# A change to a kernel

A Trainium2 kernel in raw Bass. Each change is traced through the code before it is run; then its result is given, and at the end why.

## The inputs

From the reference program:

~~~python
kernel_name = 'mk_gnn_preln_d2_gnn_r8_3ab9ff'
~~~

The reference program's inputs, by name, type and shape:

~~~text
x: float32 [12500, 64]
src: int32 [400000]
dst: int32 [400000]
edge_attr_64: float32 [400000, 64]
edge_weight: float32 [400000]
L0_gnn_W: float32 [64, 64]
L0_gnn_b: float32 [64]
L1_gnn_global_attr: float32 [512, 64]
L1_gnn_W1: float32 [192, 64]
L1_gnn_b1: float32 [64]
L1_gnn_W2: float32 [64, 64]
L1_gnn_b2: float32 [64]
L1_gnn_W3: float32 [64, 64]
L1_gnn_b3: float32 [64]
L1_gnn_g1: float32 [64]
L1_gnn_bt1: float32 [64]
L1_gnn_g2: float32 [64]
L1_gnn_bt2: float32 [64]
L1_gnn_g3: float32 [64]
L1_gnn_bt3: float32 [64]
~~~

## The kernel

This version passes the check below. Parts that the changes do not touch are left out, as marked.

~~~python
import concourse.bass as bass
from concourse import mybir
from contextlib import ExitStack
N = 12500
E = 400000
D = 64
P = 128
B = -(-N // P)
LAST = N - (B - 1) * P
NPAD = B * P
W = D + 1
T = 25
TT = E // P
CS = TT // T
ST = 5
KS = T // ST
KB = ST * B
UB = 5
# ... lines 19 to 25 stand in the diff
HC = HV * HT
TG = 17
CA = 61
# ... lines 29 to 33 left out
KEY = SPAN * B
KH = KEY // 2
RA = TA * SPAN
# ... lines 37 to 43 stand in the diff
NU = -(-E // UNIT)
NL = 27
LR = 6
PPC = 9
NP = 2 * NL * PPC + LR
PR = 6
ON_ACT = (1, 4, 6, 9, 11, 14, 16)
MADE = [sum((j in ON_ACT) == (n in ON_ACT) for j in range(1, n + 1)) for n in range(2 * PPC + 1)]
NG = 7
GB = B // NG
# ... lines 54 to 65 left out
def gnn_kernel(nc, x, src, dst, ea, ew, w0, b0, gattr, w1, b1, w2, b2, w3, b3, g1, bt1, g2, bt2, g3, bt3, out):
    f32, bf16, f16, i32 = mybir.dt.float32, mybir.dt.bfloat16, mybir.dt.float16, mybir.dt.int32
    ALU, ACT, AX = mybir.AluOpType, mybir.ActivationFunctionType, mybir.AxisListType
    ds = bass.ds
# ... lines 70 to 84 left out
    with ctx:
        def sb(name, shape, dt=f32):
            return ctx.enter_context(nc.sbuf_tensor(name, shape, dt))
        def sem(name):
            return ctx.enter_context(nc.semaphore(name))
        VT = sb("VT", [P, (B + 1) * P])
        AT = sb("AT", [P, (B + 1) * P])
        Hs = sb("Hs", [P, B * D])
        S1 = sb("S1", [P, HP // 2 + 1 + UB * T * W])
        A = VT[:, 0:B * RA]
# ... lines 95 to 97 left out
        DB = (HU + HV) * HG // 2
        dst_all = AT[0:CA, DB:DB + P * TG].bitcast(i32)
        dst_rest = AT[0:NB, DB + P * TG:DB + P * TG + P * TA].bitcast(i32)
        EB = HP // 2 + 1
        hi_b = S1[:, 0:EB].bitcast(bf16)[:, 0:HP]
        src_i = S1[:, EB + 3 * T * W:EB + 3 * T * W + TT].bitcast(i32)
        es = S1[:, EB:EB + UB * T * W].rearrange("p (q t w) -> p q t w", q=UB, t=T)
# ... lines 105 to 107 left out
        ld = S1[:, LB:LB + LR * UT * W].rearrange("p (q t w) -> p q t w", q=LR, t=UT)
        poh = Hs[:, 0:PR * UNIT].rearrange("p (q n) -> p q n", q=PR)
        xgat = S1[:, 0:T * D]
# ... lines 111 to 117 stand in the diff
        hi_i = VT[:, DB:DB + TT].bitcast(i32)
        v_b = VT[:, DB + TT:DB + TT + HP // 2 + 1].bitcast(bf16)[:, 0:HP]
        zrow = VT[0:NU * P - E // UT, 12100:12100 + UT * W]
        orow = VT[0:1, 11000:11000 + (B + 1) * ST]
        c1 = VT[0:B, 0:NP]
        c2 = VT[0:B, 1000:1000 + NP]
        Rl = AT[:, 0:COLS]
        sq_s = AT[:, COLS:2 * COLS]
        o_rows = VT[:, 0:2 * GC].rearrange("p (q n) -> p q n", q=2)
# ... lines 127 to 129 left out
        hg1, xc1, sq1, hT1 = pair_bufs(VT[:, 3200:3200 + 8 * GC])
        hg2, xc2, sq2, hT2 = pair_bufs(S1[:, 0:8 * GC])
        csum = sb("csum", [HR, HV * ST])
        sel_u = sb("sel_u", [HR, HU])
        row_u = sb("row_u", [P, 2])
        cntT = sb("cntT", [HV * ST, HU])
        tot_u = sb("tot_u", [HU, 2])
        off_u = sb("off_u", [HU, HV * ST])
        pick = sb("pick", [HU, HU, 2])
        nrow = sb("nrow", [1, B])
# ... lines 140 to 150 stand in the diff
        gew = sb("gew", [P, 2, T])
        drel = sb("drel", [P, T])
        prel = sb("prel", [P, 2, UT])
        iota_i = sb("iota_i", [P, P], i32)
        iota_f = sb("iota_f", [P, P])
        iota_b = sb("iota_b", [P, P], bf16)
        mod_i = sb("mod_i", [P, P], i32)
        pid_i = sb("pid_i", [P, 1], i32)
        pid_f = sb("pid_f", [P, 1])
        pmod_i = sb("pmod_i", [P, 1], i32)
        pmod_f = sb("pmod_f", [P, 1])
        ident = sb("ident", [P, P])
# ... lines 163 to 169 stand in the diff
        stf = sb("stf", [B, 8])
        bases2 = sb("bases2", [P, NP])
        beta_i = sb("beta_i", [1, NP], i32)
        tau_i = sb("tau_i", [1, NP], i32)
        mm_i = sb("mm_i", [P, 2], i32)
        mm_f = sb("mm_f", [P, 2])
        tmm_i = sb("tmm_i", [NB, 2, TA], i32)
        tmm_f = sb("tmm_f", [NB, 2, TA])
        bmm_i = sb("bmm_i", [NB, 2], i32)
# ... lines 179 to 181 left out
        base_w = sb("base_w", [P, 2], i32)
        bases = sb("bases", [P, 2 * RB])
        bases_i = sb("bases_i", [1, 2 * RB], i32)
# ... lines 185 to 188 left out
        cnt_s = sb("cnt_s", [P, B])
# ... lines 190 to 203 left out
        iota_k = sb("iota_k", [P, KEY], f16)
        rown = sb("rown", [P, BI])
# ... lines 206 to 210 left out
        iotak_i = S1[:, EB:EB + KEY].bitcast(i32)
        iotar_i = S1[:, EB + 700:EB + 700 + KB].bitcast(i32)
        iotap_i = S1[:, EB + 1200:EB + 1200 + NP].bitcast(i32)
        node_i = S1[:, EB + 1700:EB + 1700 + B].bitcast(i32)
        tio_i = S1[0:TB, EB + 1800:EB + 1800 + RA].bitcast(i32)
        slot_i = S1[:, EB + 2000:EB + 2000 + RA].bitcast(i32)
        slot_f = S1[:, EB + 2200:EB + 2200 + RA]
        slot_m = S1[:, EB + 2400:EB + 2400 + RA]
        mod_f = S1[:, EB + 2600:EB + 2600 + P]
        rt_i = S1[:, EB + 2800:EB + 2800 + 2 * HR].rearrange("p (k n) -> p k n", k=2).bitcast(i32)
# ... lines 221 to 228 stand in the diff
        gcol = sb("gcol", [D, 1])
        brow = sb("brow", [P, D])
# ... lines 231 to 244 left out
        rank_ps = [bank(4, KB), bank(7, KB)]
# ... lines 246 to 258 left out
        row_ps = bank(4, (B + 1) * ST, 2)
# ... lines 260 to 288 left out
        s_rb = sem("row_bases_product")
        s_ou = sem("row_offsets_ready")
# ... lines 291 to 304 stand in the diff
        s_col = sem("payload_column_ready")
        s_es = [sem(f"edge_rows_loaded_{q}") for q in range(UB)]
        s_sc = [sem(f"edge_rows_scattered_{q}") for q in range(UB)]
# ... lines 308 to 350 left out
        s_rc = sem("reciprocals_ready")
        s_rs = sem("reciprocals_stored")
# ... lines 353 to 374 left out
        s_b1 = sem("first_bias_ready")
        s_y = sem("normed_ready")
# ... lines 377 to 383 stand in the diff
            def load_rows(c, q):
                sp.dma_start(src_c[:, q, :], src_v[:, ds(c * T, T)]).then_inc(s_es[q], 16)
                sp.dma_start(es[:, q, :, 0:D],
                             ea_v[:, ds(c * T * D, T * D)].rearrange("p (t d) -> p t d", d=D)).then_inc(s_es[q], 16)
            def load_x(to):
                sp.dma_start(to[:, 0:(B - 1) * D].rearrange("p (b d) -> p b d", d=D),
                             x[0:(B - 1) * P, :].rearrange("(b p) d -> p b d", p=P)).then_inc(s_in, 16)
                sp.dma_start(to[0:LAST, (B - 1) * D:B * D], x[(B - 1) * P:N, :]).then_inc(s_in, 16)
            def load_batches(g, b, nb):
                sp.wait_ge(s_ak, g)
                for n in range(3):
                    a = tile_v[n][ds(b * TA, nb * TA), :]
                    sp.dma_start(arow_i[0:nb * TA, n, :], a.bitcast(i32) if n == 2 else a).then_inc(s_al, 16)
            def load_chunk(c, q):
                for to, a in zip((gsrc_i, gdst_i, gew), chunk_of):
                    sp.dma_start(to[:, q, 0:TG], a[ds(c * P, P), :]).then_inc(s_gm[q], 16)
            def refill(c, q, rounds):
                sp.wait_ge(s_sc[q], 16 * T * rounds)
# ... lines 402 to 417 left out
            sp.dma_start(brow[:, :], b0.rearrange("(o d) -> o d", o=1).broadcast_to([P, D])).then_inc(s_w, 16)
            load_chunk(0, 0)
            load_chunk(1, 1)
            for n in range(3):
                a = tile_v[n][0:TA, :]
                sp.dma_start(arow_i[0:TA, n, :], a.bitcast(i32) if n == 2 else a).then_inc(s_al, 16)
# ... lines 424 to 429 left out
            for i in range(NG):
# ... lines 431 to 435 left out
                if i == 1:
# ... lines 437 to 441 left out
                    with nc.allow_non_contiguous_dma(reason="one row for all partitions"):
                        sp.dma_start(bases[:, :], base_d.rearrange("(o c) f -> o (c f)", o=1).broadcast_to([P, 2 * RB])).then_inc(s_bl, 16)
# ... lines 444 to 452 left out
            for q in range(UB):
                sp.wait_ge(s_sc[q], 16 * T * (NI + 2))
            def load_unit(p, q):
                r = sp.value_load(tau_i[0:1, ds(p, 1)], min_val=0, max_val=(NU - 1) * P)
                sp.dma_start(ld[:, q, :, :].rearrange("p t w -> p (t w)"), units_v[ds(r, P), :]).then_inc(s_ld[q], 16)
# ... lines 458 to 472 left out
            def load_reciprocals(h):
                with nc.allow_non_contiguous_dma(reason="one row for 64 partitions"):
                    sp.dma_start(Hs[0:D, :], rec_d[:, h * COLS:(h + 1) * COLS].broadcast_to([D, COLS])).then_inc(s_rl, 16)
            for c in range(2 * NL + 2, CA):
                next_chunk(c, c % 2)
                if c == 2 * NL + 3:
                    sp.wait_ge(s_vt, 1)
                    sp.dma_start(cnt_d, VT[D:W, 0:NPAD]).then_inc(s_cs, 16)
                    sp.wait_ge(s_cs, 16)
                    sp.dma_start(cnt_s[:, :], cnt_d.rearrange("o (p f) -> (o p) f", p=P)).then_inc(s_cl, 16)
                if c == 2 * NL + 4:
                    sp.wait_ge(s_rc, 1)
# ... lines 485 to 494 left out
            with sp.If(extra > 0), sp.Fori(0, extra) as i:
                sp.wait_ge(s_fok, i + 1)
                for to, a in zip((gsrc_i, gdst_i, gew), all_v):
                    sp.dma_start(to[:, 0, :], a[ds(i * P, P), :]).then_inc(s_fl, 16)
# ... lines 499 to 504 left out
            sp.dma_start(out[(B - 1) * P:N, :], o_rows[0:LAST, (NG - 1) % 2, GC - D:GC]).then_inc(s_out[(NG - 1) % 2], 16)
# ... lines 506 to 508 left out
        def _(pool):
# ... lines 510 to 521 left out
            def scatter(c, q):
                pool.wait_ge(s_pos, c + 1)
                pool.wait_ge(s_col, c + 1)
                pool.sem_inc(s_pace, 1)
                for t in range(T):
                    pool.indirect_dma_start(
                        out=sorted_d, out_offset=bass.IndirectOffsetOnAxis(ap=sidx[:, q, t:t + 1], axis=0),
                        in_=es[:, q, t, :], in_offset=None).then_inc(s_sc[q], 16)
# ... lines 530 to 536 left out
                        in_offset=bass.IndirectOffsetOnAxis(ap=gsrc_i[:, q, t:t + 1], axis=0)).then_inc(s_g[q], 16)
            with pool.Fori(0, NI + 2) as i:
                for q in range(UB):
# ... lines 540 to 545 stand in the diff
                gather(2 * i, 0, i + 1)
                gather(2 * i + 1, 1, i + 1)
            gather(CA - 1, 0, CA // 2 + 1)
            pool.wait_ge(s_wa, CA + 2)
            extra = pool.value_load(nf_i[0:1, 0:1], min_val=0, max_val=CS)
            with pool.If(extra > 0), pool.Fori(0, extra) as i:
                pool.wait_ge(s_fl, 48 * i + 48)
                pool.sem_inc(s_pace, 1)
                for t in range(T):
# ... lines 555 to 558 left out
        def _(act):
            act.wait_ge(s_const, 1)
            def column(c, q, rounds):
                act.wait_ge(s_es[q], 32 * rounds)
                nc.scalar.activation(es[:, q, :, D], src_c[:, q, :], ACT.Identity, bias=ones[:, 0:1]).then_inc(s_col, 1)
# ... lines 564 to 566 left out
            def deviation(n, q):
                act.wait_ge(s_var, n + 1)
                nc.scalar.activation(ln_r[:, q, :], ln_v[:, q, :], ACT.Sqrt, bias=eps_t[:, :], scale=1.0 / D).then_inc(s_std, 1)
# ... lines 570 to 584 stand in the diff
                    column(UB + i - 1, i - 1, 2)
            def tile_weights(b, k):
                for h in range(2):
                    act.wait_ge(s_ap, 2 * (TA * b + k) + h + 5)
                    nc.scalar.copy(A_out[:, h * (B // 2):(h + 1) * (B // 2), k * SPAN:(k + 1) * SPAN],
                                   A_ps[(2 * k + h) % 3].rearrange("p (h d) -> p h d", d=SPAN)).then_inc(s_ke, 1)
            def batch_rows(b):
                act.wait_ge(s_Hd, b + 1)
                nc.scalar.copy(MT_sb[:, :], MT_all).then_inc(s_MT, 1)
            def batch_columns(b):
                act.wait_ge(s_Mp, b + 1)
                nc.scalar.copy(M_sb[0:RA, :], M_ps).then_inc(s_Ms, 1)
            def tiles(b, before):
                batch_rows(before)
                for k in range(TA):
                    tile_weights(b, k)
                    if k == 2:
                        batch_columns(before)
            for k in range(TA):
                tile_weights(0, k)
# ... lines 605 to 610 stand in the diff
            def weigh(c, q, rounds):
                act.wait_ge(s_gm[q], 48 * rounds)
                act.wait_ge(s_g[q], 16 * TG * rounds)
                for t in range(TG):
                    rows = gat[:, q, t * D:(t + 1) * D]
                    last = nc.scalar.activation(rows, rows, ACT.Copy, scale=gew[:, q, t:t + 1])
                last.then_inc(s_mw, 1)
            def pair(p, j, rounds):
                q = j % LR
                act.wait_ge(s_ld[q], 16 * rounds)
                nc.scalar.activation(nprel[:, MADE[j] % 2, :], ld[:, q, :, D], ACT.Identity, bias=bases2[:, ds(p, 1)], scale=-1.0)
# ... lines 622 to 627 left out
                nc.scalar.activation(poh[:, j % PR, :], poh[:, j % PR, :], ACT.Relu, bias=ones[:, 0:1],
                                     scale=-1.0).then_inc(s_oha, 1)
# ... lines 630 to 655 left out
            for n in range(3):
                if n:
                    act.wait_ge(s_wr, n)
                    for i in range(NG):
                        for h in range(2):
                            act.wait_ge(s_z, 2 * NG * n + 2 * i + h + 1)
# ... lines 662 to 664 left out
                nc.scalar.activation(sq_s[:, 0:COLS - BAD], Rl[:, 0:COLS - BAD], ACT.Square, bias=st[:, 2:3],
                                     accum_out=st[:, 3:4])
                nc.scalar.activation(sq_s[0:D, COLS - BAD:COLS], Rl[0:D, COLS - BAD:COLS], ACT.Square,
                                     bias=st[0:D, 2:3], accum_out=st[0:D, 4:5]).then_inc(s_dev, 1)
                act.wait_ge(s_vs, n + 1)
                nc.scalar.activation(st[:, 7:8], st[:, 6:7], ACT.Sqrt, bias=eps_t[:, :], scale=1.0 / N).then_inc(s_sd, 1)
        @block.vector
        def _(dve):
            V = nc.vector
            def fence():
                V.drain()
# ... lines 676 to 680 left out
            V.memset(Wo[:, :], 0.0)
            V.memset(st[:, :], 0.0)
            V.memset(base_f[:, :], 0.0)
# ... lines 684 to 691 stand in the diff
            V.tensor_copy(iota_b[:, :], iota_i[:, :])
            V.tensor_copy(iota_r[:, :], iotar_i)
            V.tensor_copy(iota_k[:, :], iotak_i)
# ... lines 695 to 698 left out
            V.memset(hi_b[:, TT:HP], -1.0)
            V.memset(v_b[:, TT:HP], -1.0)
            V.tensor_copy(node_f[:, :], node_i)
            V.tensor_copy(pid_f[:, :], pid_i[:, :])
            V.tensor_copy(slot_f, slot_i)
            V.tensor_single_scalar(mod_i[:, :], iota_i[:, :], D - 1, ALU.bitwise_and)
            V.tensor_single_scalar(pmod_i[:, :], pid_i[:, :], D - 1, ALU.bitwise_and)
            V.tensor_scalar(pj_i[:, :], pid_i[:, :], 57, None, ALU.mult)
            fence()
            V.tensor_single_scalar(pj_i[:, :], pj_i[:, :], 10, ALU.arith_shift_right)
# ... lines 709 to 711 left out
            V.scalar_tensor_tensor(out=pj_f[:, 1:2], in0=pj_f[:, 0:1], scalar=-float(TA), in1=pid_f[:, :],
                                   op0=ALU.mult, op1=ALU.add)
            V.tensor_scalar(batch_of[:, :], iota_f[0:TB, 0:BI], pj_f[0:TB, 0:1], None, ALU.is_equal)
            fence()
            V.tensor_copy(mod_f, mod_i[:, :])
            V.tensor_copy(pmod_f[:, :], pmod_i[:, :])
# ... lines 718 to 724 stand in the diff
            V.tensor_copy(pick[:, :, :], ident[0:HU, 0:HU].unsqueeze(2).broadcast_to([HU, HU, 2]))
            V.tensor_tensor(rt_f, rt_f, slot_m[:, 0:HR].unsqueeze(1).broadcast_to([P, 2, HR]), ALU.mult)
            fence()
            V.tensor_reduce(row_u[:, :], rt_f, AX.X, ALU.add)
            fence()
            V.tensor_scalar(cmask, ct_i[0:HR, :], row_u[0:HR, 1:2], None, ALU.is_equal)
            V.tensor_scalar(sel_u[:, :], iota_f[0:HR, 1:HU + 1], row_u[0:HR, 0:1], None, ALU.is_equal)
# ... lines 732 to 738 stand in the diff
            V.tensor_reduce(slot_of[:, :], slot_m, AX.X, ALU.add)
            V.drain().then_inc(s_const, 1)
# ... lines 741 to 743 left out
            V.drain().then_inc(s_wp, 2)
            V.drain().then_inc(s_wa, 2)
# ... lines 746 to 778 stand in the diff
            fence()
            V.tensor_copy(v_b[:, 0:TT], v_i)
            V.drain().then_inc(s_vb, 1)
            dve.wait_ge(s_hb, 1)
            for i in range(HS):
                t0, t1 = i * HG, min(HP, (i + 1) * HG)
                n = (t1 - t0) // HT
                hi_g = hi_b[:, t0:t1].rearrange("p (g t) -> p g t", t=HT)
                v_g = v_b[:, t0:t1].rearrange("p (g t) -> p g t", t=HT)
                if i >= 2:
                    dve.wait_ge(s_hp, i - 1)
                for u in range(1, HU):
                    V.tensor_scalar(hots_u[i % 2][:, 0:n, u, :], hi_g, HV * u - 0.5, None, ALU.is_ge)
# ... lines 792 to 798 stand in the diff
            V.tensor_reduce(csum[:, :].rearrange("p (v s) -> p v s", s=ST),
                            cmul.rearrange("p (v r s) -> p v s r", v=HV, s=ST), AX.X, ALU.add).then_inc(s_cs2, 1)
# ... lines 801 to 804 left out
            dve.wait_ge(s_rb, 1)
            V.tensor_copy(tot_u[:, 1:2], rb_ps)
# ... lines 807 to 827 stand in the diff
            V.tensor_reduce(mm_i[0:CA, 1:2], dst_all, AX.X, ALU.max)
            V.tensor_reduce(tmm_i[:, 0, :], tiles_b, AX.X, ALU.min)
# ... lines 830 to 837 left out
            V.tensor_tensor(tmm_f[:, 1, :], tmm_f[:, 1, :], tmm_f[:, 0, :], ALU.subtract)
            V.tensor_copy(base_f[0:CA, 0:1], mm_f[0:CA, 0:1])
            V.tensor_tensor(mm_f[0:CA, 1:2], mm_f[0:CA, 1:2], mm_f[0:CA, 0:1], ALU.subtract)
# ... lines 841 to 854 left out
            def mean_and_centre(xg, xc):
# ... lines 856 to 859 left out
                V.tensor_tensor(by_block(xc), by_block(xg), ln_m[:, :].unsqueeze(2).broadcast_to([P, GB, D]),
                                ALU.subtract).then_inc(s_xc, 1)
            def normalise(n, q, xc, sq, hg):
                dve.wait_ge(s_sq, n + 1)
                V.tensor_reduce(ln_v[:, q, :], by_block(sq), AX.X, ALU.add).then_inc(s_var, 1)
# ... lines 865 to 867 left out
                V.scalar_tensor_tensor(out=by_block(hg), in0=by_block(xc), scalar=0.0,
                                       in1=ln_q[:, :].unsqueeze(2).broadcast_to([P, GB, D]),
                                       op0=ALU.max, op1=ALU.mult).then_inc(s_h, 1)
            def table_rows(i):
                dve.wait_ge(s_Hp, i + 1)
                V.tensor_tensor(by_block(Hs[:, i * GC:(i + 1) * GC]), by_block(V_all),
                                brow[:, :].unsqueeze(1).broadcast_to([P, GB, D]), ALU.add).then_inc(s_Hs, 1)
            dve.wait_ge(s_in, 32)
            dve.wait_ge(s_w, 16 * 33)
            mean_and_centre(X1[:, 0:GC], xc1[:, 0, :])
# ... lines 878 to 885 stand in the diff
            table_rows(NG - 1)
            starts = orow[:, :].rearrange("p (b s) -> p b s", s=ST)[:, :, 0]
            V.tensor_tensor(nrow[:, :], starts[:, 1:B + 1], starts[:, 0:B], ALU.subtract).then_inc(s_nr, 1)
# ... lines 889 to 893 left out
            V.tensor_tensor(stf[:, 1:2], stf[:, 0:1], nbk[:, :], ALU.add)
            V.tensor_scalar(stf[:, 2:3], nbk[:, :], 0.5, None, ALU.is_gt)
            fence()
            V.tensor_scalar(sti[:, 1:2], stf[:, 1:2], 1.0, None, ALU.subtract)
            fence()
            V.tensor_single_scalar(sti[:, 2:3], sti[:, 0:1], UNIT - 1, ALU.bitwise_and)
            V.tensor_single_scalar(sti[:, 1:2], sti[:, 1:2], 10, ALU.arith_shift_right)
# ... lines 901 to 931 left out
            V.tensor_tensor(bias[:, 0:1], small_ps[:, 1:2], vecs[:, 0:1], ALU.add).then_inc(s_b1, 1)
# ... lines 933 to 936 left out
            def keys(g, nt):
# ... lines 938 to 959 left out
                V.tensor_tensor(arow[0:nt, 3, :], arow[0:nt, 3, :], arow[0:nt, 4, :], ALU.subtract).then_inc(s_ak, 1)
            def columns(g, b, nb):
                dve.wait_ge(s_at, g + 1)
                V.tensor_copy(acol[:, :].rearrange("p (n t) -> p n t", t=TB)[:, :, 0:nb * TA], aT_ps[:, 0:2, 0:nb * TA])
                V.tensor_scalar(rown[0:RA, 0:nb], ab_ps[:, 0:nb], slot_of[0:RA, :], None, ALU.add)
                fence()
                V.tensor_tensor(rown[0:RA, 0:nb], rown[0:RA, 0:nb],
                                bases[0:RA, :].rearrange("p (c f) -> p f c", f=2)[:, 1, ds(b, nb)], ALU.subtract)
                fence()
            def add_batch(b):
                to = dve.value_load(bases_i[0:1, ds(2 * b + 1, 1)], min_val=0, max_val=N - 1)
                dve.wait_ge(s_aw, b + 1)
                a = AT[0:D, ds(to, P)]
                V.tensor_tensor(a, a, aw_ps, ALU.add)
            def tiles(b, j, before=None):
                for k in range(TA):
                    t = j * TA + k
                    dve.wait_ge(s_ap, 2 * (TA * b + k) + 2)
                    V.tensor_scalar(khot[:, k % 2, :], iota_k[:, :], acol[:, t:t + 1], None, ALU.is_equal)
                    V.scalar_tensor_tensor(out=wlo[:, k % 2, :, :], in0=iota_b[:, :].unsqueeze(1).broadcast_to([P, 3, P]),
                                           scalar=acol[:, TB + t:TB + t + 1], in1=aT_ps[:, 2:5, t:t + 1].broadcast_to([P, 3, P]),
                                           op0=ALU.is_equal, op1=ALU.mult).then_inc(s_kh, 1)
                    if k == 9:
                        if before is not None:
                            add_batch(before)
                        V.tensor_scalar(roh[0:RA, :], iota_f[0:RA, :], rown[0:RA, j:j + 1], None, ALU.is_equal).then_inc(s_ro, 1)
            keys(0, TA)
            columns(0, 0, 1)
# ... lines 988 to 1002 stand in the diff
            V.memset(VT[0:W, :], 0.0)
            V.tensor_copy(iota_ps, iota_i[:, :])
            fence()
            def chunk(c, q, rounds):
# ... lines 1007 to 1009 left out
                V.tensor_scalar(drel[:, 0:TG], drel[:, 0:TG], bases[:, ds(2 * c, 1)], outs[:, :], ALU.subtract, ALU.add)
                fence()
                dve.wait_ge(s_wp, c + 2)
                V.tensor_tensor(S_oh.rearrange("p (t i) -> p t i", i=P),
                                iota_ps.unsqueeze(1).broadcast_to([P, TG, P]),
                                drel[:, 0:TG].unsqueeze(2).broadcast_to([P, TG, P]), ALU.is_equal).then_inc(s_S, 1)
            def add_chunk(c):
                to = dve.value_load(bases_i[0:1, ds(2 * c, 1)], min_val=0, max_val=N - 1)
# ... lines 1018 to 1021 left out
            def add_chunk_odd(c):
                to = dve.value_load(bases_i[0:1, ds(2 * c, 1)], min_val=0, max_val=N - 1)
# ... lines 1024 to 1027 left out
            def pair(p, j, rounds):
# ... lines 1029 to 1032 left out
                V.tensor_tensor(poh[:, j % PR, :].rearrange("p (t i) -> p t i", i=P),
                                iota_ps.unsqueeze(1).broadcast_to([P, UT, P]),
                                prel[:, MADE[j] % 2, :].unsqueeze(2).broadcast_to([P, UT, P]), ALU.is_equal).then_inc(s_oh, 1)
            def add_pair(p, j):
                to = dve.value_load(beta_i[0:1, ds(p, 1)], min_val=0, max_val=NPAD)
# ... lines 1038 to 1041 left out
            for q in range(UB):
                dve.wait_ge(s_sc[q], 16 * T * (NI + 2))
# ... lines 1044 to 1061 left out
            for c in range(2 * NL + 1, CA):
                (add_chunk_odd if c % 2 == 0 else add_chunk)(c - 1)
                chunk(c, c % 2, c // 2 + 1)
                if c == 2 * NL + 2:
# ... lines 1066 to 1070 left out
                    V.tensor_tensor(cnt_s[:, :], cnt_s[:, :], node_f[:, :], ALU.mult).then_inc(s_rc, 1)
                if c in (2 * NL + 4, 2 * NL + 6):
# ... lines 1073 to 1075 left out
                    V.tensor_tensor(v, v, Hs[0:D, :], ALU.mult).then_inc(s_ve, 1)
# ... lines 1077 to 1082 left out
            with dve.If(extra > 0), dve.Fori(0, extra) as i:
                dve.wait_ge(s_fl, 48 * i + 48)
                dve.wait_ge(s_fd, 16 * T * i + 16 * T)
# ... lines 1086 to 1089 left out
                with dve.Fori(0, B) as j:
                    dve.wait_ge(s_fm, i * B + j + 1)
                    V.tensor_tensor(Sx.rearrange("p (t i) -> p t i", i=P), iota_f[:, :].unsqueeze(1).broadcast_to([P, T, P]),
                                    drel[:, :].unsqueeze(2).broadcast_to([P, T, P]), ALU.is_equal).then_inc(s_fs, 1)
# ... lines 1094 to 1108 left out
            for i in range(NG):
                if i + 1 < NG:
                    centre(i + 1, (i + 1) % 2)
                if i >= 2:
                    dve.wait_ge(s_hTp, NG + i - 1)
                normalise(NG + i, i % 2, xc2[:, i % 2, :], sq2[:, i % 2, :], hg2[:, i % 2, :])
            for n in range(3):
                dve.wait_ge(s_r, 2 * NG * (n + 1))
                V.memset(Rl[D:P, COLS - BAD:COLS], 0.0)
                fence()
                V.tensor_reduce(st[:, 0:1], Rl, AX.X, ALU.add).then_inc(s_sum, 1)
                dve.wait_ge(s_tot, n + 1)
                V.tensor_scalar(st[:, 1:2], small_ps[:, 2:3], 1.0 / N, None, ALU.mult)
                V.tensor_scalar(st[:, 2:3], small_ps[:, 2:3], -1.0 / N, None, ALU.mult).then_inc(s_mean, 1)
                dve.wait_ge(s_dev, n + 1)
                V.tensor_tensor(st[:, 5:6], st[:, 3:4], st[:, 4:5], ALU.add).then_inc(s_vp, 1)
# ... lines 1125 to 1133 left out
                V.tensor_tensor(st[:, 11:12], vecs[:, 6 + n:7 + n], st[:, 10:11], ALU.subtract).then_inc(s_bn, 1)
                if n < 2:
                    V.tensor_scalar(Ws[:, :], Wd[:, 3 + n, :], st[:, 9:10], None, ALU.mult)
                    dve.wait_ge(s_bp, n + 1)
                    V.tensor_tensor(bias[:, n + 1:n + 2], small_ps[:, 4:5], vecs[:, n + 1:n + 2], ALU.add).then_inc(s_wr, 1)
            fence()
            for i in range(NG):
                V.tensor_scalar(hg2[:, i % 2, :], Rl[:, i * GC:(i + 1) * GC], st[:, 9:10], st[:, 11:12],
                                ALU.mult, ALU.add).then_inc(s_y, 1)
# ... lines 1143 to 1145 left out
                V.tensor_tensor(o_rows[:, i % 2, :], X2[:, i * GC:(i + 1) * GC], T_all, ALU.add).then_inc(s_o, 1)
        @block.tensor
        def _(pe):
            mm = nc.tensor.matmul
            pe.wait_ge(s_const, 1)
            def transpose_h(hg):
                for j in range(GP):
                    last = nc.tensor.transpose(T_ps[j], hg[:, j * P:(j + 1) * P], ident[:, :])
                return last
            def table_product(i):
                pe.wait_ge(s_h, i + 1)
                transpose_h(hg1[:, i % 2, :]).then_inc(s_hTp, 1)
                pe.wait_ge(s_hTs, i + 1)
                pe.wait_ge(s_Hs, i + 1)
# ... lines 1160 to 1176 stand in the diff
                for g in range(groups):
                    last = mm(cnt_ps, hots_u[i % 2][:, g, :, :].rearrange("p k t -> p (k t)"),
                              hots_v[i % 2][:, g, :, :].rearrange("p k t -> p (k t)"),
                              start=(i == 0 and g == 0), stop=(i == HS - 1 and g == groups - 1))
                last.then_inc(s_hp, 1)
            pe.wait_ge(s_cs2, 1)
            mm(cntT_ps, csum[:, :], sel_u[:, :], start=True, stop=True).then_inc(s_ct, 1)
            pe.wait_ge(s_ctT, 1)
            mm(ex_ps, cntT[:, :], before[0:HV * ST, 0:HV * ST], start=True, stop=True)
            mm(tot_ps, cntT[:, :], ones[0:HV * ST, 0:1], start=True, stop=True).then_inc(s_ex, 1)
            pe.wait_ge(s_tu, 1)
            mm(rb_ps, before[0:HU, 0:HU], tot_u[:, 0:1], start=True, stop=True).then_inc(s_rb, 1)
            pe.wait_ge(s_ou, 1)
            for u in range(HU):
                w = min(HV * ST, (B + 1) * ST - u * HV * ST)
# ... lines 1192 to 1204 stand in the diff
            mm(st_ps[:, 1:2], nrow[:, :], ones[0:1, 0:1], start=True, stop=True).then_inc(s_st, 1)
            pe.wait_ge(s_cn, 1)
            mm(cum_ps, before[0:B, 0:B], stf[:, 3:4], start=True, stop=True).then_inc(s_cu, 1)
            pe.wait_ge(s_cc, 1)
            mm(beta_ps, ones[0:B, :], c1, start=True, stop=True)
            mm(dup_ps, ones[0:B, :], c2, start=True, stop=True).then_inc(s_bp2, 1)
            pe.wait_ge(s_nw, 1)
            mm(small_ps[:, 6:7], ones[:, :], badf[:, 3:4], start=True, stop=True)
            mm(small_ps[:, 1:2], w1c[:, :], gcol[:, :], start=True, stop=True).then_inc(s_cum, 1)
            def transposed(g, nb):
                nt = nb * TA
                pe.wait_ge(s_ak, g + 1)
                mm(ab_ps[:, 0:nb], tile_of[0:nt, :], abatch[0:nt, 0:nb], start=True, stop=True)
                for n in range(5):
                    last = nc.tensor.transpose(aT_ps[:, n, 0:nt], arow[0:nt, n, :], ident[0:nt, 0:nt])
                last.then_inc(s_at, 1)
            def batch_columns(b):
                pe.wait_ge(s_MT, b + 1)
                mm(M_ps, MT_sb[:, :], fold[:, 0:D], start=True, stop=True).then_inc(s_Mp, 1)
            def batch_sum(b):
# ... lines 1225 to 1231 stand in the diff
                        pe.wait_ge(s_ke, 2 * (TA * b + k) + h + 1)
                        for n in range(3):
                            last = mm(A_ps[(2 * k + h) % 3], wlo[:, k % 2, n, :], khot[:, k % 2, h * KH:(h + 1) * KH],
                                      start=(n == 0), stop=(n == 2))
                        last.then_inc(s_ap, 1)
                    if before is not None and k == 1:
# ... lines 1238 to 1243 stand in the diff
                for h in range(h0, h1):
# ... lines 1245 to 1266 stand in the diff
            def window(c, q):
                pe.wait_ge(s_S, c + 1)
                pe.wait_ge(s_mw, c + 1)
                pe.wait_ge(s_wa, c + 1)
                for t in range(TG):
                    last = mm(win_ps[q], gat[:, q, t * D:(t + 1) * D], S_oh[:, t * P:(t + 1) * P],
                              start=(t == 0), stop=(t == TG - 1))
                last.then_inc(s_wp, 1)
            def pair(p, j, made):
                pe.wait_ge(s_oha if j in ON_ACT else s_oh, made)
                pe.wait_ge(s_pa, p + 4)
                for t in range(UT):
                    last = mm(pair_ps[j % 2], ld[:, j % LR, t, :], poh[:, j % PR, t * P:(t + 1) * P],
                              start=(t == 0), stop=(t == UT - 1))
                last.then_inc(s_pp, 1)
# ... lines 1282 to 1293 left out
            with pe.If(extra > 0), pe.Fori(0, extra) as i:
                with pe.Fori(0, B) as j:
                    pe.wait_ge(s_fs, i * B + j + 1)
                    for t in range(T):
                        last = mm(f_ps, xgat[:, t * D:(t + 1) * D], Sx[:, t * P:(t + 1) * P], start=(t == 0), stop=(t == T - 1))
                    last.then_inc(s_fm, 1)
            pe.wait_ge(s_rest, 1)
            def node_sums(i):
                for b in range(GB):
                    last = nc.tensor.transpose(V_all[:, b * D:(b + 1) * D], AT[0:D, (i * GB + b) * P:(i * GB + b + 1) * P],
                                               ident[0:D, 0:D])
                last.then_inc(s_at2, 1)
            def first_layer(i):
                if i + 1 < NG:
                    pe.wait_ge(s_xc, NG + i + 1)
                    node_sums(i + 1)
                pe.wait_ge(s_h, NG + i + 1)
                transpose_h(hg2[:, i % 2, :]).then_inc(s_hTp, 1)
                pe.wait_ge(s_hTs, NG + i + 1)
                ve = VT[0:D, i * GB * P:(i + 1) * GB * P].rearrange("p (j q n) -> p j q n", q=2, n=P)
                for h, (j0, j1) in enumerate(((0, H0 // P), (H0 // P, GP))):
# ... lines 1315 to 1319 left out
                    mm(z, Wo[:, :], ve[:, j0:j1, 1, :], start=False, stop=True).then_inc(s_z, 1)
# ... lines 1321 to 1324 left out
            for n in range(3):
                if n:
                    pe.wait_ge(s_wr, n)
                    for i in range(NG):
                        for h in range(2):
                            pe.wait_ge(s_r, 2 * NG * n + 2 * i + h - 1)
                            mm(Z_ps[h], Ws[:, :], Rl[:, i * GC + h * H0:i * GC + H0 + h * H1], start=True, stop=True).then_inc(s_z, 1)
                pe.wait_ge(s_sum, n + 1)
                mm(small_ps[:, 2:3], fold[:, :], st[:, 0:1], start=True, stop=True).then_inc(s_tot, 1)
                pe.wait_ge(s_vp, n + 1)
                mm(small_ps[:, 3:4], fold[:, :], st[:, 5:6], start=True, stop=True).then_inc(s_vtot, 1)
                if n < 2:
                    pe.wait_ge(s_bn, n + 1)
                    mm(small_ps[:, 4:5], Wd[:, 3 + n, :], st[:, 11:12], start=True, stop=True).then_inc(s_bp, 1)
# ... lines 1339 to 1358 left out
~~~

## The check

Each version is built for the chip and then run in the instruction-level simulator with its race detector on. The run must end, and the outputs must be finite and agree with the reference within bounds. A version can fail by a data race, a semaphore race, a deadlock, NaN or inf, wrong values, a read of memory that it has not written, or a refusal by the build. The simulator fills memory that was never written with NaN and refuses most reads of bytes that still belong to an earlier tile. The race detector takes semaphore waits and drains, with what follows from them, as order. Queue order serves between TensorE's matmuls and transposes, except in the row-tile case below; on another engine it does not order a compute instruction's write after an earlier compute instruction's read, whatever the distance. It also counts as data races, when nothing orders them, two engines on one PSUM bank and 32-partition quadrant, reads included; two matmuls from different row tiles of one tiling mode into one bank and quadrant; and two Pool instructions in which different Q7 cores both read or both write the same 16 partitions, the cores being counted from each operand's start partition. A wait on an engine's compute instruction covers its earlier compute instructions. Most reads of SBUF or PSUM bytes last written under another tensor's name are refused, padding included.

## Change 1, to the kernel above

~~~diff
--- before.py
+++ after.py
@@ -19,7 +19,7 @@
 HU = 7
 HV = 16
 HT = 15
-HP = -(-TT // HT) * HT
+HP = -(-(TT + T) // HT) * HT
 HG = 42 * HT
 HS = -(-HP // HG)
 HR = HU * HT
@@ -37,7 +37,6 @@
 BI = 5
 NI = CS // UB - 2
 TB = BI * TA
-NR = UB * KS
 RB = max(CA, NB)
 UNIT = 1024
 UT = UNIT // P
@@ -111,7 +110,6 @@
         Sx = S1[:, T * D:T * D + T * P]
         iotap_f = AT[0:B, 11726:11726 + NP]
         cmask = AT[0:HR, 12230:12230 + HC]
-        dig_f = VT[0:2, DB:DB + 2 * KB].rearrange("p (k n) -> p k n", k=2)
         hots_u = [a[:, 0:HU * HG // 2].bitcast(bf16).rearrange("p (g k t) -> p g k t", k=HU, t=HT) for a in (VT, AT)]
         hots_v = [a[:, HU * HG // 2:DB].bitcast(bf16).rearrange("p (g k t) -> p g k t", k=HV, t=HT) for a in (VT, AT)]
         v_i = AT[:, DB:DB + TT].bitcast(i32)
@@ -140,11 +138,9 @@
         src_c = sb("src_c", [P, UB, T], i32)
         sidx = sb("sidx", [P, UB, T], i32)
         pos_f = sb("pos_f", [P, 2, T])
-        O = sb("O", [P, 3, KB], f16)
-        seen = sb("seen", [P, KB], f16)
-        digits = sb("digits", [2, KB], f16)
-        digit_w = sb("digit_w", [2, P], f16)
-        Xr = sb("Xr", [P, 2, KB])
+        O = sb("O", [P, KS, KB], f16)
+        starts_r = sb("starts_r", [P, KB])
+        Xr = sb("Xr", [P, KB])
         iota_r = sb("iota_r", [P, KB], f16)
         gsrc_i = sb("gsrc_i", [P, 2, T], i32)
         gdst_i = sb("gdst_i", [P, 2, T], i32)
@@ -163,7 +159,7 @@
         fold = sb("fold", [P, P])
         before = sb("before", [P, P])
         before_h = sb("before_h", [P, P], f16)
-        ones_h = sb("ones_h", [P, P], f16)
+        last_row = sb("last_row", [P, P])
         ones = sb("ones", [P, P])
         nbk = sb("nbk", [B, 1])
         sti = sb("sti", [B, 3], i32)
@@ -221,8 +217,6 @@
         rt_f = S1[:, EB + 3050:EB + 3050 + 2 * HR].rearrange("p (k n) -> p k n", k=2)
         ct_i = S1[:, EB + 3300:EB + 3300 + HC].bitcast(i32)
         cmul = VT[0:HR, DB + 1000:DB + 1000 + HC]
-        dig_i = Xr[0:2, 0, :].bitcast(i32)
-        dig_h = Xr[0:2, 1, :].bitcast(i32)
         Wd = sb("Wd", [P, 5, P])
         Wo = sb("Wo", [D, P])
         w1c = sb("w1c", [D, P])
@@ -291,14 +285,16 @@
         s_nr = sem("bucket_counts_ready")
         s_st = sem("bucket_starts_product")
         s_ob = sem("offsets_broadcast")
-        s_dig = sem("offset_digits_ready")
+        s_dig = sem("first_starts_ready")
         s_cn = sem("pair_counts_ready")
         s_cu = sem("pair_counts_summed")
         s_cc = sem("pair_masks_ready")
         s_bp2 = sem("pair_tables_product")
         s_pt = sem("pair_tables_ready")
         s_O = sem("bucket_one_hots_ready")
-        s_L = sem("ranks_product")
+        s_L = sem("chunk_starts_product")
+        s_R = sem("chunk_ends_ready")
+        s_rc = sem("next_starts_in_sbuf")
         s_X = sem("ranks_taken")
         s_pos = sem("positions_ready")
         s_pace = sem("pool_passed_a_wait")
@@ -377,7 +373,7 @@
         s_yT = sem("normed_transposed")
         s_o = sem("out_rows_ready")
         s_out = [sem("out_stored_even"), sem("out_stored_odd")]
-        cuts = [2 * KS + (2 * NR - 2 * KS) * i // NG for i in range(NG + 1)]
+        cuts = [2 + (2 * UB - 2) * i // NG for i in range(NG + 1)]
         block = ctx.enter_context(nc.Block())
         @block.sync
         def _(sp):
@@ -540,6 +536,7 @@
                     scatter(UB * i + q, q)
             pool.wait_ge(s_sc[0], 16 * T * (NI + 2))
             pool.wait_ge(s_sc[1], 16 * T * (NI + 2))
+            pool.wait_ge(s_O, KS * CS + KS)
             pool.wait_ge(s_Ho[0], 16 * 4)
             pool.wait_ge(s_Ho[1], 16 * 3)
             with pool.Fori(0, CA // 2) as i:
@@ -570,15 +567,25 @@
             def transposed_h(n, hT):
                 act.wait_ge(s_hTp, n + 1)
                 nc.scalar.copy(hT, T_all).then_inc(s_hTs, 1)
+            def next_starts(m):
+                act.wait_ge(s_R, m + 1)
+                nc.scalar.copy(starts_r[:, :], rank_ps[KS % 2]).then_inc(s_rc, 1)
             act.wait_ge(s_hi, 1)
             nc.scalar.copy(hi_b[:, 0:TT], hi_i).then_inc(s_hb, 1)
-            for q in range(UB):
+            column(0, 0, 1)
+            column(1, 1, 1)
+            next_starts(0)
+            column(2, 2, 1)
+            next_starts(1)
+            for q in range(3, UB):
                 column(q, q, 1)
             square(0, xc1[:, 0, :], sq1[:, 0, :])
             for i in range(NG):
                 if i + 1 < NG:
                     q = (i + 1) % 2
                     square(i + 1, xc1[:, q, :], sq1[:, q, :])
+                for m in range(cuts[i], cuts[i + 1]):
+                    next_starts(m)
                 deviation(i, i % 2)
                 transposed_h(i, hT1[:, 0, :])
                 if 0 < i <= UB:
@@ -605,6 +612,7 @@
             with act.Fori(0, NI) as i:
                 for j in range(BI):
                     column(UB * i + 2 * UB + j, j, i + 3)
+                    next_starts(UB * i + 2 * UB + j)
                     tiles(BI * i + j + 1, BI * i + j)
             batch_rows(NB - 1)
             batch_columns(NB - 1)
@@ -684,8 +692,6 @@
             V.memset(badf[:, :], 0.0)
             V.memset(eps_t[:, :], EPS)
             V.memset(ones[:, :], 1.0)
-            V.memset(ones_h[:, :], 1.0)
-            V.memset(seen[:, :], 0.0)
             V.drain().then_inc(s_zero, 1)
             dve.wait_ge(s_iota, 1)
             V.tensor_copy(iota_f[:, :], iota_i[:, :])
@@ -718,7 +724,7 @@
             V.tensor_scalar(ident[:, :], iota_f[:, :], pid_f[:, :], None, ALU.is_equal)
             V.tensor_scalar(before[:, :], iota_f[:, :], pid_f[:, :], None, ALU.is_gt)
             V.tensor_scalar(before_h[:, :], iota_f[:, :], pid_f[:, :], None, ALU.is_gt)
-            V.tensor_scalar(digit_w[:, :], ones[0:2, :], pid_f[0:2, :], None, ALU.mult)
+            V.tensor_scalar(last_row[:, :], ones[:, :], pid_f[:, :], float(P - 1), ALU.mult, ALU.is_equal)
             V.tensor_scalar(tile_of[:, :], tio_i, pj_f[0:TB, 1:2], None, ALU.is_equal)
             V.tensor_scalar(slot_m, iota_f[:, 0:RA], pid_f[:, :], None, ALU.is_equal)
             fence()
@@ -732,7 +738,6 @@
             fence()
             V.scalar_tensor_tensor(out=sel_u[:, :], in0=iota_f[0:HR, 0:HU], scalar=row_u[0:HR, 0:1], in1=sel_u[:, :],
                                    op0=ALU.is_equal, op1=ALU.subtract)
-            V.tensor_scalar(digit_w[:, :], digit_w[:, :], -2047.0, 2048.0, ALU.mult, ALU.add)
             V.tensor_scalar(fold[:, :], mod_f, pmod_f[:, :], None, ALU.is_equal)
             V.tensor_tensor(slot_m, slot_m, slot_f, ALU.mult)
             fence()
@@ -746,33 +751,32 @@
             V.drain().then_inc(s_pa, 5)
             V.drain().then_inc(s_fok, 1)
             V.drain().then_inc(s_fm, 1)
-            def turn(n):
-                return 2 if n % NR == NR - 1 else n % NR % 2
-            def one_hots(k, n):
-                V.tensor_tensor(O[:, turn(n), :].rearrange("p (b s) -> p b s", s=ST),
-                                iota_r[:, :].rearrange("p (b s) -> p b s", s=ST),
-                                hi_b[:, ds(k * ST, ST)].unsqueeze(1).broadcast_to([P, B, ST]),
-                                ALU.is_equal).then_inc(s_O, 1)
-            def rank(k, n, q, last=False, freed=None):
-                j = n % KS
-                fence()
-                dve.wait_ge(s_L, k + 1)
-                if not last:
-                    V.tensor_tensor(seen[:, :], seen[:, :], O[:, turn(n), :], ALU.add)
-                    one_hots(k + 1, n + 1)
-                hot = O[:, turn(n), :].rearrange("p (b s) -> p s b", s=ST)
-                ranks_of = rank_ps[n % NR % 2].rearrange("p (b s) -> p s b", s=ST)
-                at = pos_f[:, n // KS % 2, :]
-                for s in range(ST):
-                    done = V.tensor_tensor_reduce(out=Xr[:, n % NR % 2, s * B:(s + 1) * B], in0=hot[:, s, :], in1=ranks_of[:, s, :],
-                                                  scale=1.0, scalar=0.0, op0=ALU.mult, op1=ALU.add,
-                                                  accum_out=at[:, j * ST + s:j * ST + s + 1])
-                done.then_inc(s_X, 1)
-                if j == KS - 1:
+            def one_hots(m):
+                for k in range(KS):
+                    V.tensor_tensor(O[:, k, :].rearrange("p (b s) -> p b s", s=ST),
+                                    iota_r[:, :].rearrange("p (b s) -> p b s", s=ST),
+                                    hi_b[:, ds(m * T + k * ST, ST)].unsqueeze(1).broadcast_to([P, B, ST]),
+                                    ALU.is_equal).then_inc(s_O, 1)
+            def ranks(m, q, n, freed=None):
+                dve.wait_ge(s_L, m + 1)
+                at = pos_f[:, n, :]
+                for k in range(KS):
+                    up = V.tensor_tensor(rank_ps[(k + 1) % 2], rank_ps[k % 2], O[:, k, :], ALU.add)
+                    if k == KS - 1:
+                        up.then_inc(s_R, 1)
+                    hot = O[:, k, :].rearrange("p (b s) -> p s b", s=ST)
+                    ranks_of = rank_ps[k % 2].rearrange("p (b s) -> p s b", s=ST)
+                    for s in range(ST):
+                        done = V.tensor_tensor_reduce(out=Xr[:, s * B:(s + 1) * B], in0=hot[:, s, :], in1=ranks_of[:, s, :],
+                                                      scale=1.0, scalar=0.0, op0=ALU.mult, op1=ALU.add,
+                                                      accum_out=at[:, k * ST + s:k * ST + s + 1])
+                    if k == KS - 1:
+                        done.then_inc(s_X, 1)
                     fence()
-                    if freed is not None:
-                        dve.wait_ge(s_sc[q], freed)
-                    V.tensor_copy(sidx[:, q, :], at).then_inc(s_pos, 1)
+                if freed is not None:
+                    dve.wait_ge(s_sc[q], freed)
+                V.tensor_copy(sidx[:, q, :], at).then_inc(s_pos, 1)
+                one_hots(m + 1)
             dve.wait_ge(s_src, 16)
             V.tensor_single_scalar(hi_i, src_i, 7, ALU.arith_shift_right).then_inc(s_hi, 1)
             V.tensor_scalar(v_i, src_i, 7, HV - 1, ALU.arith_shift_right, ALU.bitwise_and)
@@ -792,7 +796,7 @@
                 for v in range(HV):
                     last = V.tensor_scalar(hots_v[i % 2][:, 0:n, v, :], v_g, float(v), None, ALU.is_equal)
                 last.then_inc(s_hot, 1)
-            one_hots(0, 0)
+            one_hots(0)
             dve.wait_ge(s_hp, HS)
             V.tensor_tensor(cmul, cnt_ps, cmask, ALU.mult)
             fence()
@@ -807,21 +811,10 @@
             fence()
             V.tensor_scalar(off_u[:, :], ex_ps, tot_u[:, 1:2], None, ALU.add).then_inc(s_ou, 1)
             dve.wait_ge(s_ob, 1)
-            V.tensor_copy(dig_i, row_ps[:, 0:KB])
-            V.tensor_copy(orow[:, :], row_ps[0:1, :])
-            fence()
-            V.tensor_single_scalar(dig_h, dig_i, 11, ALU.arith_shift_right)
-            V.tensor_single_scalar(dig_i, dig_i, 2047, ALU.bitwise_and)
-            fence()
-            V.tensor_copy(dig_f[:, 1, :], dig_h)
-            V.tensor_copy(dig_f[:, 0, :], dig_i)
-            fence()
-            V.tensor_tensor(dig_f[:, 0, :], dig_f[:, 0, :], dig_f[:, 1, :], ALU.subtract)
-            fence()
-            V.scalar_tensor_tensor(out=digits[:, :], in0=dig_f[:, 0, :], scalar=pid_f[0:2, :], in1=dig_f[:, 1, :],
-                                   op0=ALU.mult, op1=ALU.add).then_inc(s_dig, 1)
-            for n in range(2 * KS):
-                rank(n, n, n // KS)
+            V.tensor_copy(starts_r[0:1, :], row_ps[0:1, 0:KB])
+            V.tensor_copy(orow[:, :], row_ps[0:1, :]).then_inc(s_dig, 1)
+            for m in range(2):
+                ranks(m, m, m)
             dve.wait_ge(s_da, 48)
             tiles_b = dst_rest.rearrange("b (t e) -> b t e", e=P)
             V.tensor_reduce(mm_i[0:CA, 0:1], dst_all, AX.X, ALU.min)
@@ -878,8 +871,8 @@
             for i in range(NG):
                 if i + 1 < NG:
                     mean_and_centre(X1[:, (i + 1) * GC:(i + 2) * GC], xc1[:, (i + 1) % 2, :])
-                for n in range(cuts[i], cuts[i + 1]):
-                    rank(n, n % NR, n % NR // KS, freed=16 * T if n >= NR else None)
+                for m in range(cuts[i], cuts[i + 1]):
+                    ranks(m, m % UB, m % 2, freed=16 * T if m >= UB else None)
                 normalise(i, i % 2, xc1[:, i % 2, :], sq1[:, i % 2, :], hg1[:, i % 2, :])
                 if i:
                     table_rows(i - 1)
@@ -988,15 +981,13 @@
             tiles(0, 0)
             keys(1, TB)
             with dve.Fori(0, NI) as i:
-                k = NR * i + 2 * NR
                 for j in range(BI):
                     b = BI * i + j + 1
                     if j == 2:
                         keys(i + 2, TB)
-                    for n in range(KS * j, KS * (j + 1)):
-                        rank(k + n, n, n // KS, freed=16 * T * i + 32 * T)
-                        if n == 0:
-                            columns(i + 1, b, BI)
+                    ranks(UB * i + 2 * UB + j, j, j % 2, freed=16 * T * i + 32 * T)
+                    if j == 0:
+                        columns(i + 1, b, BI)
                     tiles(b, j, b - 1)
             add_batch(NB - 1)
             dve.wait_ge(s_Hd, NB)
@@ -1160,17 +1151,17 @@
                 for j in range(GP):
                     last = mm(V_ps[j], hT1[:, 0, j * P:(j + 1) * P], Wd[:, 0, :], start=True, stop=True)
                 last.then_inc(s_Hp, 1)
-            def turn(n):
-                return 2 if n % NR == NR - 1 else n % NR % 2
-            def rank_product(k, n):
-                to = rank_ps[n % NR % 2]
-                pe.wait_ge(s_O, k + 1)
-                mm(to, digit_w[:, :], digits[:, :], start=True, stop=False)
-                mm(to, ones_h[:, :], seen[:, :], start=False, stop=False)
-                mm(to, before_h[:, :], O[:, turn(n), :], start=False, stop=True).then_inc(s_L, 1)
-            def rank(k, n):
-                pe.wait_ge(s_X, k + (n % NR == NR - 1))
-                rank_product(k + 1, n + 1)
+            def starts_product(m, first=False):
+                pe.wait_ge(s_O, KS * m + KS)
+                if first:
+                    mm(rank_ps[0], ones[0:1, :], starts_r[0:1, :], start=True, stop=False)
+                else:
+                    pe.wait_ge(s_X, m)
+                    pe.wait_ge(s_rc, m)
+                    mm(rank_ps[0], last_row[:, :], starts_r[:, :], start=True, stop=False)
+                for k in range(KS):
+                    last = mm(rank_ps[0], before_h[:, :], O[:, k, :], start=False, stop=(k == KS - 1))
+                last.then_inc(s_L, 1)
             for i in range(HS):
                 pe.wait_ge(s_hot, i + 1)
                 groups = (min(HP, (i + 1) * HG) - i * HG) // HT
@@ -1192,13 +1183,13 @@
                 last = mm(row_ps[:, u * HV * ST:u * HV * ST + w], pick[:, u, :], off_u[:, 0:w], start=True, stop=True)
             last.then_inc(s_ob, 1)
             pe.wait_ge(s_dig, 1)
-            rank_product(0, 0)
-            for n in range(2 * KS):
-                rank(n, n)
+            starts_product(0, first=True)
+            for m in range(2):
+                starts_product(m + 1)
             pe.wait_ge(s_w, 16 * 33)
             for i in range(NG):
-                for n in range(cuts[i], cuts[i + 1]):
-                    rank(n, n % NR)
+                for m in range(cuts[i], cuts[i + 1]):
+                    starts_product(m + 1)
                 table_product(i)
             pe.wait_ge(s_nr, 1)
             mm(st_ps[:, 0:1], orow[:, :].rearrange("p (b s) -> p b s", s=ST)[:, 0:B, 0], ones[0:1, 0:1], start=True, stop=True)
@@ -1225,7 +1216,7 @@
                 pe.wait_ge(s_ro, b + 1)
                 pe.wait_ge(s_Ms, b + 1)
                 mm(aw_ps, M_sb[0:RA, :], roh[0:RA, :], start=True, stop=True).then_inc(s_aw, 1)
-            def tiles(b, before=None):
+            def tiles(b, before=None, chunk=None):
                 for k in range(TA):
                     pe.wait_ge(s_kh, TA * b + k + 1)
                     for h in range(2):
@@ -1238,6 +1229,8 @@
                         batch_columns(before)
                     if before is not None and k == 5:
                         batch_sum(before)
+                    if chunk is not None and k == 8:
+                        starts_product(chunk)
             def batch_rows(b, h0, h1):
                 if h0 == 0:
                     pe.wait_ge(s_ke, 2 * TA * b + 2 * TA + 3)
@@ -1245,22 +1238,16 @@
                     last = mm(MT_ps[h % 2], Hs[:, h * D:(h + 1) * D], A[:, h * RA:(h + 1) * RA], start=(h < 2), stop=(h >= B - 2))
                 if h1 == B:
                     last.then_inc(s_Hd, 1)
-            def rows_and_ranks(b, k, n0, group=None):
-                at = [B * j // (KS + 1) for j in range(KS + 2)]
-                for j in range(KS):
-                    batch_rows(b, at[j], at[j + 1])
-                    if j == 0 and group is not None:
-                        transposed(group, BI)
-                    rank(k + n0 + j, n0 + j)
-                batch_rows(b, at[KS], B)
             transposed(0, 1)
             tiles(0)
             with pe.Fori(0, NI) as i:
-                k = NR * i + 2 * NR
                 for j in range(BI):
                     b = BI * i + j
-                    rows_and_ranks(b, k, KS * j, i + 1 if j == 0 else None)
-                    tiles(b + 1, b)
+                    batch_rows(b, 0, B // 7)
+                    if j == 0:
+                        transposed(i + 1, BI)
+                    batch_rows(b, B // 7, B)
+                    tiles(b + 1, b, UB * i + 2 * UB + j + 1)
             batch_rows(NB - 1, 0, B)
             batch_columns(NB - 1)
             batch_sum(NB - 1)
~~~

### Trace

1. Hunks in order.
 - `HP` goes from 3135 to 3150. `NR`, `dig_f`, `seen`, `digits`, `digit_w`, `ones_h`, `dig_i` and `dig_h` go.
 - `O` becomes `[P, KS, KB]`, `Xr` becomes `[P, KB]`; `starts_r` and `last_row` are new.
 - Semaphores: `s_dig` and `s_L` are renamed in meaning; `s_R` and `s_rc` are new.
 - `cuts` now counts chunks. Pool gets a wait on `s_O`.
 - ACT gets `next_starts` (reads `rank_ps[1]`, writes `starts_r`).
 - DVE: `one_hots`/`ranks` per chunk, running sums in `rank_ps` (banks 4 and 7).
 - PE: `starts_product` once per chunk, in the main loop in `tiles` at k == 8.

2. Sizes. TT = 3125, T = 25, CS = 125, KS = 5, KB = 490, NI = 23. The last `one_hots(125)` reads columns 3125 to 3149 of `hi_b`, and HP = 3150, with `V.memset(hi_b[:, TT:HP], -1.0)` filling them. 3150 / 630 = 5, so HS stays 5. SBUF per partition in bytes: +1960 (O) −980 −980 −256 −1960 (Xr) +1960 (starts_r) −256 +512 +32 (S1) = +32. Growth is negligible.

3. Is every byte of `starts_r` written before it is read? Product 0 reads row 0 only, written by `V.tensor_copy(starts_r[0:1, :], row_ps[0:1, 0:KB])`, covered by `s_dig` on the next copy. Products from 1 on read all rows; ACT's copy writes all 128, and PE waits `s_rc` ≥ m. `last_row` is 1 where pid = 127, so the product broadcasts row 127. That row holds the start plus partitions below 127, plus its own five one-hots: the next chunk's start. The arithmetic closes. `row_ps` shares bank 4 with `rank_ps[0]`, and `s_dig` follows both reads of it.

4. Banks inside `ranks`. At k = 0, DVE reads bank 4 and writes bank 7; at k = 4 it reads bank 4 and writes bank 7 again, then increments `s_R`. ACT reads bank 7 while DVE's reductions read bank 4, so the two engines are apart. PE rewrites bank 4 only after `pe.wait_ge(s_X, m)`, the last reduction. DVE rewrites bank 7 only after `s_L`, which PE gives after `s_rc`. Each k ends with `fence()`, covering `Xr` and the reuse of both banks. One PSUM input per DVE instruction: legal.

5. Is `pos_f` reused without order? In the loop j = 4 and the next j = 0 both use n = 0. The `sidx` copy precedes `one_hots(m + 1)`, PE waits on those through `s_O`, and DVE waits on `s_L` before writing. Ordered. `O` itself is rewritten after DVE's wait on `s_L` and its fences.

6. Counts and deadlock. `cuts` = 2, 3, 4, 5, 6, 7, 8, 10, so m = 2 to 9. Main loop: m = 10 to 124. `starts_product(10)` comes with m = 9 in `cuts`, so the first loop trip has its `s_L` = 11. Middle trip: DVE ranks m, ACT `next_starts(m)`, then PE's product m+1 at k = 8, all before DVE's next `ranks`, which would need it. Last: product 125 waits `s_O` 630 = 126 · 5, `s_X` 125 and `s_rc` 125; all are reached. Pool waits `KS * CS + KS` = 630, also reached. No cycle is printed.

7. Are the new semaphore names free? The diff adds `s_rc = sem("next_starts_in_sbuf")` next to `s_L`. Further down, unchanged, stands `s_rc = sem("reciprocals_ready")`. Both assignments are in the same function, and the second is later, before any engine's block. So `next_starts`, `starts_product`, and the old users all hold the second semaphore; the first is never used. The hardware names differ, so no build error follows from the strings.

8. Effect on the new users. ACT increments it 125 times, and PE's waits 1 to 125 come before the single DVE increment, so the rank pipeline still works: DVE's `dve.wait_ge(s_Hd, NB)` puts the reciprocal work after PE's product 125, hence after all 125 ACT increments. The 126 increments are thus totally ordered, and which one meets a given value is fixed.

9. Effect on the old users. SP at c = 2·NL + 4 = 58 runs `sp.wait_ge(s_rc, 1)`, meant for `V.tensor_tensor(cnt_s[:, :], cnt_s[:, :], node_f[:, :], ALU.mult).then_inc(s_rc, 1)`. The value is already 125 from ACT, and the wait now proves only that `next_starts(0)` ended. The DVE increment is number 126. What SP then issues is in left-out lines; `load_reciprocals` reads `rec_d` and `s_rs` is named "reciprocals_stored", so the store takes `cnt_s` into `rec_d`.

10. Can another wait supply the order? At c = 57 SP starts the load into `cnt_s` with `s_cl` and prints no wait on it. `next_chunk(58, 0)` is left out; a wait for buffer 0 to be free concerns chunk 56's gathers and matmul, which precede or run beside DVE's reciprocal work. DVE's multiply must wait for `s_cl`, a DMA round trip of about 2 µs by the Trainium skill's DMA page. That page also says that two DMAs through one engine are not ordered: the store may read `cnt_s` while its own load is landing. So the store's read is unordered with both the DVE write and the earlier DMA write.

11. Weighing. Banks, counts, sizes and `starts_r` close. The rebound `s_rc` is certain on every schedule: SP's wait is empty, and its DMA of `cnt_s` races the vector engine's reciprocals. A semaphore race is the rival label, but the increments are ordered among themselves (step 8), so the data race is the more natural report. Wrong values would follow behind it. The forecast is a data race on `cnt_s`.

Verdict before the run: it fails with a data race (chance of passing: 4 in 100).

### Result

The version failed with a data race.

~~~text
RaceCondition: Single-core race (core 0)
READ(cnt_s) without proper synchronization with prior op WRITE(cnt_s) which is DVE instruction #14068, but this READ is only synchronized with DVE instructions through #14065. The current op is SDMA packets on HWDGE queue of SP (qSPDynamicHW) engines 0,1,2,3,4,5,6,7,8,9,10,11,12,13,14,15 (#1046 on engine 0).
Prior Instruction I-6355 : DVE TensorTensor out=[dt.float32@cnt_s_set:[[98, 128], [1, 98]]] in=[dt.float32@cnt_s_set:[[98, 128], [1, 98]], dt.float32@node_f_set:[[98, 128], [1, 98]]] op=AluOpType.mult  update:S[reciprocals_ready]++1
Current Instruction I-794 :  SP DMACopy wait:S[reciprocals_ready]>=1 out=[dt.float32@rec_d_set:[[98, 128], [1, 98]]] in=[dt.float32@cnt_s_set:[[98, 128], [1, 98]]] queue=qSPDynamicHW mode=Copy oob_is_err=True cce_op=AluOpType.bypass single_packet=False ant_dge_precooked=True  update:S[reciprocals_stored]+=16
~~~

## Trying a fix

Steps 7 and 9 found this: in the message, SP's store I-794 waits for `reciprocals_ready` >= 1, which ACT's `next_starts` copies already met, so DVE's multiply I-6355, instruction #14068, is uncovered; only #14065 is. The new semaphore needs its own Python name at all three uses.

~~~diff
--- before.py
+++ after.py
@@ -295,5 +295,5 @@
         s_L = sem("chunk_starts_product")
         s_R = sem("chunk_ends_ready")
-        s_rc = sem("next_starts_in_sbuf")
+        s_next_starts = sem("next_starts_in_sbuf")
         s_X = sem("ranks_taken")
         s_pos = sem("positions_ready")
@@ -570,5 +570,5 @@
             def next_starts(m):
                 act.wait_ge(s_R, m + 1)
-                nc.scalar.copy(starts_r[:, :], rank_ps[KS % 2]).then_inc(s_rc, 1)
+                nc.scalar.copy(starts_r[:, :], rank_ps[KS % 2]).then_inc(s_next_starts, 1)
             act.wait_ge(s_hi, 1)
             nc.scalar.copy(hi_b[:, 0:TT], hi_i).then_inc(s_hb, 1)
@@ -1158,5 +1158,5 @@
                 else:
                     pe.wait_ge(s_X, m)
-                    pe.wait_ge(s_rc, m)
+                    pe.wait_ge(s_next_starts, m)
                     mm(rank_ps[0], last_row[:, :], starts_r[:, :], start=True, stop=False)
                 for k in range(KS):
~~~

`reciprocals_ready` again gets only the multiply's increment, so SP's wait for 1 covers the write of `cnt_s`. `next_starts_in_sbuf` gets 125 increments, and PE waits for 1 to 125, as before. The semaphore was already allocated, so no count grows. The remaining risk is a later fault that the race hid, such as wrong ranks or a clash in left-out lines; the traced arithmetic makes that unlikely. Chance of passing: 90 in 100.

The patched version passed the check.

The run confirms the rename: SP's wait depends on the multiply again, and no second fault shows in the simulator (the patched version was not run on a chip). "only #14065 is" is false: the message covers DVE's instructions through #14065. "all three uses" means the allocation and two uses. The patch cures the fault, adds no order beyond what the change meant, and gives up no part of it. No printed line needs the same mending.

## Why change 1 failed

By Python's rule, the last binding of a name in a function before its use decides which semaphore the engine blocks get. A wait for at least 1 proves the multiply only while nothing else raises that semaphore first.

In the passing kernel the printed lines show only DVE's multiply raising it, so the same SP wait protected the read.

A chip would be exposed too. The Trainium skill's DMA page says any semaphore wait happens on the issuing sequencer, and this wait no longer holds the DMA back. The store could then carry counts not yet finished, giving wrong output (not run).

The trace in hindsight. The trace's forecast was right. Step 7 decided it, by finding the second binding; steps 8 and 9 hold with 125 ACT increments and DVE's as number 126. Recounted, `HP` = 3150, 630 one-hots and `cuts` 2 to 10 hold, and the patched version passed with all of them unchanged.

Step 9 inferred the store from `cnt_s` to `rec_d` out of names; I-794 confirms it. Step 10 rested on left-out lines: `next_chunk`, DVE's wait on `s_cl`, and the store's order against the DMA load of `cnt_s`. The message settles only the pair with DVE; whether the failing version also left the pair with the load unordered stays open, while the patched version shows no race there. The choice of label in step 11 is settled: the report is a data race, not a semaphore race. The wrong values of step 11 were not shown by a run.

To carry over. When a change adds a semaphore, search the whole function for another assignment of its Python name, before or after the new one, and then recount every wait on it, since an old `>= 1` may already be met by the new increments.
